# A change to a kernel

A Trainium2 kernel in Tile. Each change is traced through the code before it is run; then its result is given, and at the end why.

## The inputs

From the reference program:

~~~python
kernel_name = 'mk_hybrid_d1_jaxref_r4_5aaeb0'
~~~

The reference program's inputs, by name, type and shape:

~~~text
L0_attn_a_x: float32 [2, 2048, 256]
L0_attn_a_w_in: float32 [768, 256]
L0_attn_a_b_in: float32 [768]
L0_attn_a_w_out: float32 [256, 256]
L0_attn_a_b_out: float32 [256]
L0_attn_b_Wq: float32 [256, 256]
L0_attn_b_bq: float32 [256]
L0_attn_b_Wk: float32 [256, 256]
L0_attn_b_bk: float32 [256]
L0_attn_b_Wv: float32 [256, 256]
L0_attn_b_bv: float32 [256]
L0_attn_b_temperature: float32 [16, 1, 1]
L0_ffn_W_fc: float32 [1024, 256]
L0_ffn_W_proj: float32 [256, 1024]
~~~

## The kernel

This version passes the check below.

~~~python
from contextlib import ExitStack
import concourse.bass as bass
import concourse.tile as tile
from concourse import mybir
from concourse.masks import make_identity
from concourse._compat import with_exitstack
F32 = mybir.dt.float32
BF16 = mybir.dt.bfloat16
AF = mybir.ActivationFunctionType
ALU = mybir.AluOpType
AX = mybir.AxisListType
PSUM = bass.MemoryType.PSUM
DRAM = bass.MemoryType.DRAM
P = 128
NB = 2
T = 2048
D = 256
H = 16
DH = 16
F = 1024
EPS = 1e-5
UB = 2
NU = NB * T // (UB * P)
GROUPS = [2] * 7 + [1, 1]
PR, PM, PO = 3, 1, 1
SB, XR, STK, XS, QB = 7, 7, 6, 2, 3
RATIO = 0.56
RATE = (0.43, 1.15), (0.65, 1.5), (0.6, 1.15)
CAP = 0.85, 2.3
LATE = 4, 6, 8
G_NORM, G_T, G_H, G_STAGE, G_LOAD, G_EVAC = 4, 2, 3, 4, 8, 0
LOG = 0
@with_exitstack
def hybrid_kernel(ctx: ExitStack, tc: tile.TileContext, x, wq, wk, wv, bq, bk, bv, wo, bo,
                  Wq, bq2, Wk, bk2, Wv, bv2, temp, wfc, wproj, out):
    nc = tc.nc
    V, S, G, PE = nc.vector, nc.scalar, nc.gpsimd, nc.tensor
    cp = ctx.enter_context(tc.tile_pool(name="const", bufs=1))
    sp = ctx.enter_context(tc.tile_pool(name="s", bufs=1))
    gp = ctx.enter_context(tc.tile_pool(name="g", bufs=1))
    dp = ctx.enter_context(tc.tile_pool(name="d", bufs=1, space=DRAM))
    pr = ctx.enter_context(tc.tile_pool(name="pr", bufs=PR, space=PSUM))
    pm = ctx.enter_context(tc.tile_pool(name="pm", bufs=PM, space=PSUM))
    po = ctx.enter_context(tc.tile_pool(name="po", bufs=PO, space=PSUM))
    ident = cp.tile([P, P], F32, name="ident")
    make_identity(nc, ident)
    mhalf = cp.tile([P, 4], F32, name="mhalf")
    G.memset(mhalf, -0.5)
    def wload(w, n, name, eng=nc.sync):
        k = w.shape[0] // P
        t = cp.tile([P, k, n], F32, name=name)
        eng.dma_start(t, w.rearrange("(k p) n -> p k n", p=P))
        return t
    def colbias(b, name):
        t = cp.tile([P, 2], F32, name=name)
        nc.sync.dma_start(t, b.rearrange("(m p) -> p m", p=P))
        return t
    def rowbias(bs, name):
        t = cp.tile([P, len(bs) * D], F32, name=name)
        for i, b in enumerate(bs):
            nc.sync.dma_start(t[:, i * D:(i + 1) * D], b.partition_broadcast(P))
        return t
    xf = x.rearrange("b t d -> (b t) d")
    of = out.rearrange("b t d -> (b t) d")
    x0 = [sp.tile([P, 2, 4, D], F32, tag="s", bufs=SB, name=f"x0_{i}") for i in range(2)]
    for gl in range(4):
        (nc.sync, S)[gl % 2].dma_start(x0[gl // 2][:, gl % 2], xf[gl * 512:(gl + 1) * 512, :].rearrange(
            "(t p) d -> p t d", p=P))
    wk_s, wq_s = wload(wk, D, "wk_s"), wload(wq, D, "wq_s")
    bk_s, bq_s = colbias(bk, "bk_s"), colbias(bq, "bq_s")
    wv_s = wload(wv, D, "wv_s", S)
    bv_s = rowbias([bv], "bv_s")
    wo_s = wload(wo, D, "wo_s", S)
    bo_s = rowbias([bo], "bo_s")
    wfc_s = wload(wfc, F, "wfc_s", S)
    wproj_s = wload(wproj, D, "wproj_s", S)
    wkv_s = cp.tile([P, 2, 2 * D], F32, name="wkv_s")
    S.dma_start(wkv_s[:, :, 0:D], Wk.rearrange("(k p) n -> p k n", p=P))
    S.dma_start(wkv_s[:, :, D:2 * D], Wv.rearrange("(k p) n -> p k n", p=P))
    wq2_s = wload(Wq, D, "wq2_s", S)
    bkv_s = rowbias([bk2, bv2], "bkv_s")
    bq2_s = colbias(bq2, "bq2_s")
    ntemp = cp.tile([P, H], F32, name="ntemp")
    nc.sync.dma_start(ntemp, temp.rearrange("h a b -> (h a b)").partition_broadcast(P))
    G.tensor_scalar(ntemp, ntemp, -1.0, 1.0, ALU.mult, ALU.mult)
    qk_d = [dp.tile([2, H, 3, DH, T], BF16, name=f"qk_d{b}") for b in range(NB)]
    v_d = dp.tile([NB * T, D], F32, name="v_d")
    st, sb, xrs, hid, ys, made = {}, {}, {}, {}, {}, set()
    at = [None, None]
    hot = [True]
    def vec():
        return V if hot[0] else G
    def add(out, a, b):
        vec().tensor_tensor(out, a, b, ALU.add)
    def rows_of(dram, blk, nb):
        return dram[blk * P:(blk + nb) * P, :].rearrange("(t p) d -> p t d", p=P)
    def norm(X, xh, nb, nm):
        st_ = gp.tile([P, 4, 6], F32, tag="st", bufs=2, name=f"st_{nm}")
        mv = gp.tile([P, 4, 2], F32, tag="mv", bufs=2, name=f"mv_{nm}")
        rs = gp.tile([P, 2, 4], F32, tag="rs", bufs=2, name=f"rs_{nm}")
        for t in range(nb):
            V.bn_stats(st_[:, t, :], X[:, t, :])
        for t in range(nb):
            V.bn_aggr(mv[:, t, :], st_[:, t, :])
        G.tensor_scalar(rs[:, 0, 0:nb], mv[:, 0:nb, 1], EPS, 1.0, ALU.add, ALU.mult)
        G.tensor_tensor(rs[:, 1, 0:nb], rs[:, 0, 0:nb], mhalf[:, 0:nb], ALU.pow)
        G.tensor_scalar(rs[:, 0, 0:nb], mv[:, 0:nb, 0], -1.0, 1.0, ALU.mult, ALU.mult)
        for t in range(nb):
            vec().tensor_scalar(xh[:, t, :], X[:, t, :], rs[:, 0, t:t + 1], rs[:, 1, t:t + 1], ALU.add, ALU.mult)
    def psum(nm):
        return pm.tile([P, 512], F32, tag="pm", name=f"ps_{nm}")
    def early_psum(nm):
        return po.tile([P, 512], F32, tag="po", name=f"ps_{nm}")
    def transposed(xh, xT, nm):
        yield .44, 0, "oc", G_NORM
        ps = psum(f"t{nm}").rearrange("p (c t) -> p c t", c=2)
        for c in range(2):
            for t in range(UB):
                PE.transpose(ps[:, c, t * P:(t + 1) * P], xh[:, t, c * P:(c + 1) * P], ident)
        S.copy(xT, ps)
    def unit_norm(X, nm):
        yield 0, 2.8, "", 0
        xh = gp.tile([P, UB, D], F32, tag="xa", bufs=XS, name=f"xh_{nm}")
        norm(X, xh, UB, nm)
        xT = gp.tile([P, 2, UB * P], F32, tag="xT", bufs=XS, name=f"xT_{nm}")
        yield from transposed(xh, xT, nm)
        return xT
    def split(src, nm, eng):
        parts = gp.tile([P, 3, 512], BF16, tag="parts", bufs=2, name=f"parts_{nm}")
        rem = gp.tile([P, 512], F32, tag="rem", bufs=1, name=f"rem_{nm}")
        eng.tensor_scalar(parts[:, 0, :], src, 1.0, 1.0, ALU.mult, ALU.mult)
        eng.tensor_tensor(rem, src, parts[:, 0, :], ALU.subtract)
        eng.tensor_scalar(parts[:, 1, :], rem, 1.0, 1.0, ALU.mult, ALU.mult)
        eng.tensor_tensor(parts[:, 2, :], rem, parts[:, 1, :], ALU.subtract)
        return parts
    def proj_qk(b, t0, i, m, xT, eng, pool=psum):
        w, bb = ((wk_s, bk_s), (wq_s, bq_s))[i]
        nm = f"qk{b}_{t0}_{m}_{i}"
        for c in range(2):
            yield .86, 3.6 * c, "oc"[c], 0
            if c == 0:
                ps = pool(nm)
            PE.matmul(ps[:, 0:512], w[:, c, m * P:(m + 1) * P], xT[:, c, :], start=(c == 0), stop=(c == 1))
        qf = gp.tile([P, 512], F32, tag="qf", bufs=2, name=f"qf_{nm}")
        S.activation(qf, ps[:, 0:512], AF.Identity, bias=bb[:, m:m + 1])
        parts = split(qf, nm, eng)
        for r in range(3):
            nc.sync.dma_start(qk_d[b][i, m * 8:(m + 1) * 8, r, :, t0 * P:t0 * P + 512], parts[:, r, :])
        made.add((b, t0, i, m))
    def by_unit(nm, xT, w, cost, pool=psum):
        for t in range(UB):
            yield .86, cost * t, "oc"[t], 0
            if t == 0:
                ps = pool(nm)
            for c in range(2):
                PE.matmul(ps[:, t * D:(t + 1) * D], xT[:, c, t * P:(t + 1) * P], w[:, c, :],
                          start=(c == 0), stop=(c == 1))
        return ps
    def plus(ps, bias, nm):
        t = gp.tile([P, UB, D], F32, tag="qf", bufs=2, name=f"pl_{nm}")
        S.copy(t.rearrange("p t d -> p (t d)"), ps)
        add(t, t, bias.unsqueeze(1).to_broadcast([P, UB, D]))
        return t
    def proj_v(b, t0, xT, pool=psum):
        for i in range(2):
            blk = b * (T // P) + t0 + UB * i
            ps = yield from by_unit(f"v{blk}", xT[:, :, i * UB * P:(i + 1) * UB * P], wv_s, 1.2, pool)
            nc.sync.dma_start(rows_of(v_d, blk, UB), plus(ps, bv_s, f"v{blk}"))
            made.add(blk)
    def prep_a(b, t0):
        xT = gp.tile([P, 2, 512], F32, tag="xT4", bufs=1, name=f"xTa_{b}_{t0}")
        for i in range(2):
            yield 0, 2.8, "", 0
            blk = b * (T // P) + t0 + UB * i
            X = gp.tile([P, UB, D], F32, tag="xa", bufs=XS, name=f"xa_{blk}")
            nc.sync.dma_start(X, rows_of(xf, blk, UB))
            norm(X, X, UB, f"a{blk}")
            yield from transposed(X, xT[:, :, i * UB * P:(i + 1) * UB * P], f"a{blk}")
        for i in range(2):
            for m in range(2):
                yield from proj_qk(b, t0, i, m, xT, G)
        yield from proj_v(b, t0, xT)
    def rest_a(xT0):
        for t0 in range(0, 16, 4):
            yield from proj_qk(0, t0, 0, 1, xT0[t0 // 4], G, early_psum)
        for t0 in range(0, 16, 4):
            for m in range(2):
                if (t0, m) != (0, 0):
                    yield from proj_qk(0, t0, 1, m, xT0[t0 // 4], G, early_psum)
            yield from proj_v(0, t0, xT0[t0 // 4], early_psum)
    def row_pair(rows, scale, nm, out=None):
        ma = sp.tile([P, 2, 2], F32, tag="ma", bufs=4, name=f"ma_{nm}")
        s2 = []
        for r, (lhsT, rhs, total) in enumerate(rows):
            s_ = sp.tile([P, T], F32, tag="s", bufs=SB, name=f"s_{nm}_{r}")
            s2.append(s_)
            for hf in range(2):
                ps = pr.tile([P, 1024], F32, tag="pr", name=f"psr_{nm}_{r}_{hf}")
                for c in range(2):
                    at[0] = PE.matmul(ps[:, c * 512:(c + 1) * 512], lhsT,
                                      rhs[:, hf * 1024 + c * 512:hf * 1024 + (c + 1) * 512], start=True, stop=True)
                at[1] = V.tensor_scalar(s_[:, hf * 1024:(hf + 1) * 1024], ps, scale, ma[:, r, 0:1] if hf else None,
                                        ALU.mult, ALU.min, accum_out=ma[:, r, hf:hf + 1])
                if hf == 0:
                    yield
            S.activation(s_, s_, AF.Exp, bias=ma[:, r, 1:2], scale=-1.0, accum_out=total)
            if r == 1 and out:
                out(s2)
            yield
    def load_rep_inner(dst, src):
        nc.sync.dma_start(dst[0:96], src.unsqueeze(0).to_broadcast([2] + list(src.shape)))
        nc.sync.dma_start(dst[96:128], src[0:32])
    def load_rep_outer(dst, src):
        for p, reps in enumerate((3, 3, 2)):
            nc.sync.dma_start(dst[48 * p:48 * p + 16 * reps],
                              src[16 * p:16 * (p + 1)].unsqueeze(0).to_broadcast([reps, 16, src.shape[1]]))
    def attn_a(u0, nu):
        b, t0, nb = u0 * UB // (T // P), u0 * UB % (T // P), nu * UB
        R = gp.tile([P, 4, H], F32, tag="R", bufs=3, name=f"R_{u0}")
        for i in range(nu):
            st[u0 + i] = R[:, i * UB:(i + 1) * UB]
        rows = []
        for h in range(H):
            need([(b, t, 0, h // 8) for t in range(0, 16, 4)] + [(b, t0 // 4 * 4, 1, h // 8)])
            kst = sp.tile([P, T], BF16, tag="stk", bufs=STK, name=f"kst_{u0}_{h}")
            load_rep_inner(kst, qk_d[b][0, h].rearrange("r d t -> (r d) t"))
            qst = sp.tile([P, 512], BF16, tag="qst", bufs=3, name=f"qst_{u0}_{h}")
            load_rep_outer(qst[:, 0:nb * P],
                           qk_d[b][1, h].rearrange("r d t -> (r d) t")[:, t0 * P:(t0 + nb) * P])
            for t in range(nb):
                rows.append((qst[:, t * P:(t + 1) * P], kst, R[:, t, h:h + 1]))
                if len(rows) == 2:
                    yield from row_pair(rows, -0.25, f"a{u0}_{h}_{t}")
                    rows = []
    def post_a(u):
        yield 0, 1.6, "", 0
        blk = u * UB
        need([blk])
        R = st[u]
        ri = gp.tile([P, UB, H], F32, tag="ri", bufs=2, name=f"ri_{u}")
        V.reciprocal(ri, R)
        vec().tensor_tensor(ri, ri, R, ALU.mult)
        o = gp.tile([P, UB, D], F32, tag="xa", bufs=XS, name=f"o_{u}")
        nc.sync.dma_start(o, rows_of(v_d, blk, UB))
        xr = xrs[u] = gp.tile([P, UB, D], F32, tag="xr", bufs=XR, name=f"xr_{u}")
        nc.sync.dma_start(xr, rows_of(xf, blk, UB))
        for t in range(UB):
            ov = o[:, t, :].rearrange("p (h d) -> p h d", d=DH)
            vec().tensor_tensor(ov, ov, ri[:, t, :].unsqueeze(2).to_broadcast([P, H, DH]), ALU.mult)
        posted.add(u)
        oT = gp.tile([P, 2, UB * P], F32, tag="xT", bufs=XS, name=f"oT_{u}")
        yield from transposed(o, oT, f"o{u}")
        ps = yield from by_unit(f"o{u}", oT, wo_s, 2.3)
        add(xr, xr, plus(ps, bo_s, f"o{u}"))
    def ffn_in(u, k, job):
        nm = f"{k}_{u}"
        xT = yield from unit_norm(xrs[u], f"f{nm}")
        h = hid[u] = gp.tile([P, F // P, UB * P], F32, tag=f"h{job.has['h']}", bufs=1, name=f"h_{nm}")
        for f in range(0, F // P, 2):
            for i in range(2):
                yield .86, 1.24 * i, "oc"[i], 0 if f else G_T
                if i == 0:
                    ps = psum(f"h{nm}_{f}")
                for c in range(2):
                    PE.matmul(ps[:, i * 256:(i + 1) * 256], wfc_s[:, c, (f + i) * P:(f + i + 1) * P], xT[:, c, :],
                              start=(c == 0), stop=(c == 1))
            rl = gp.tile([P, 512], F32, tag="rl", bufs=2, name=f"rl_{nm}_{f}")
            S.activation(rl, ps, AF.Relu)
            vec().tensor_tensor(h[:, f:f + 2, :].rearrange("p f t -> p (f t)"), rl, rl, ALU.mult)
    def ffn_out(u, k, job):
        nm, h = f"{k}_{u}", hid[u]
        for t in range(UB):
            for f in range(F // P):
                if f % 2 == 0:
                    flags = "o" if (t, f) == (0, 0) else "c" if (t, f) == (1, 6) else ""
                    yield .86, 0, flags, G_H if flags == "o" else 0
                    if flags == "o":
                        ps = psum(f"y{nm}")
                PE.matmul(ps[:, t * D:(t + 1) * D], h[:, f, t * P:(t + 1) * P], wproj_s[:, f, :],
                          start=(f == 0), stop=(f == F // P - 1))
        y = ys[u] = gp.tile([P, 512], F32, tag=f"y{job.has['k']}", bufs=1, name=f"y_{nm}")
        S.copy(y, ps)
    def spikes(u, k, job):
        nm, y = f"{k}_{u}", ys[u]
        acc, mem, spk = (gp.tile([P, 512], F32, tag=f"{a}{job.has['k']}", bufs=1, name=f"{a}_{nm}")
                         for a in ("acc", "mem", "spk"))
        for i in range(5):
            yield 0, 5.5 if i else 1.5, "", 0 if i else 2
            if i == 0:
                vec().tensor_scalar(acc, y, 1.0, None, ALU.is_gt)
                continue
            before, last = (mem, spk) if i > 1 else (y, acc)
            if hot[0]:
                V.scalar_tensor_tensor(mem, before, 0.9, y, ALU.mult, ALU.add)
            else:
                G.tensor_scalar(mem, before, 0.9, 1.0, ALU.mult, ALU.mult)
                add(mem, mem, y)
            vec().tensor_tensor(mem, mem, last, ALU.subtract)
            vec().tensor_scalar(spk, mem, 1.0, None, ALU.is_gt)
            add(acc, acc, spk)
        yield 0, 1.7, "", 0
        vec().tensor_scalar(acc, acc, 0.2, 1.0, ALU.mult, ALU.mult)
        xv = xrs[u].rearrange("p t d -> p (t d)")
        add(xv, xv, acc)
    def prep_b(u):
        xT = yield from unit_norm(xrs[u], f"b{u}")
        kv_d = []
        for t in range(UB):
            nm = f"b{u}_{t}"
            for c in range(2):
                yield .86, 5.3 * c, "oc"[c], 0 if t else G_T
                if c == 0:
                    ps = psum(f"kv{nm}")
                PE.matmul(ps, xT[:, c, t * P:(t + 1) * P], wkv_s[:, c, :], start=(c == 0), stop=(c == 1))
            kv = gp.tile([P, 512], F32, tag="qf", bufs=2, name=f"kv_{nm}")
            S.copy(kv, ps)
            add(kv, kv, bkv_s)
            hd = (u * UB + t) % H
            vec().tensor_scalar(kv[:, 0:D], kv[:, 0:D], ntemp[:, hd:hd + 1], 1.0, ALU.mult, ALU.mult)
            parts = split(kv, nm, vec())
            kd = dp.tile([2, 3, P, D], BF16, tag="kvd", bufs=12, name=f"kvd_{nm}")
            for i in range(2):
                nc.sync.dma_start(kd[i].rearrange("r p d -> p r d"), parts[:, :, i * D:(i + 1) * D])
            kv_d.append(kd)
        qT = gp.tile([P, 2, UB * P], F32, tag="qT", bufs=QB, name=f"qT_{u}")
        for m in range(2):
            yield .86, 0, "oc"[m], 0
            if m == 0:
                ps = psum(f"q2{u}").rearrange("p (m t) -> p m t", m=2)
            for c in range(2):
                PE.matmul(ps[:, m, :], wq2_s[:, c, m * P:(m + 1) * P], xT[:, c, :], start=(c == 0), stop=(c == 1))
        for m in range(2):
            S.activation(qT[:, m, :], ps[:, m, :], AF.Identity, bias=bq2_s[:, m:m + 1])
        sb[u] = kv_d, qT
    def attn_b(u):
        for t in range(UB):
            yield from attn_b_block(u, t)
    def attn_b_block(u, t):
        kv_d, qT = sb[u]
        xr = xrs[u]
        nm = f"{u}_{t}"
        kst = sp.tile([P, T], BF16, tag="stk", bufs=STK, name=f"kb_{nm}")
        vst = sp.tile([P, T], BF16, tag="stk", bufs=STK, name=f"vb_{nm}")
        rows = kv_d[t].rearrange("i r (d j) c -> i (r d) (j c)", d=DH)
        load_rep_outer(kst, rows[0])
        load_rep_inner(vst, rows[1])
        acc = po.tile([P, 512], F32, tag="po", name=f"po_{nm}")
        rr = sp.tile([P, 2 * 8], F32, tag="rr", bufs=2, name=f"rr_{nm}")
        ri = sp.tile([P, 2 * 8], F32, tag="rri", bufs=2, name=f"rri_{nm}")
        qs = sp.tile([P, 17, DH], F32, tag="qs", bufs=2, name=f"qs_{nm}")
        G.memset(qs[:, 0, :], 0.0)
        qb = qT[:, :, t * P:(t + 1) * P].rearrange("p m (d j) -> p m d j", j=8)
        def outs(j, e2):
            def scaled():
                V.reciprocal(ri[:, 2 * j:2 * j + 2], rr[:, 2 * j:2 * j + 2])
                G.tensor_tensor(qs[:, 2 * j + 1:2 * j + 3, :], qb[:, :, :, j],
                                ri[:, 2 * j:2 * j + 2].unsqueeze(2).to_broadcast([P, 2, DH]), ALU.mult)
            def product(r):
                w = qs[:, 2 * j + r:2 * j + r + 2, :].rearrange("p u d -> p (u d)")
                for c in range(4):
                    ins = PE.matmul(acc[32 * c:32 * (c + 1), :], w, e2[r][:, c * 512:(c + 1) * 512],
                                    start=(j == 0 and r == 0), stop=(j == 7 and r == 1))
                    if c == 0:
                        paced(ins)
            later(LATE[0], scaled)
            later(LATE[1], lambda: product(0))
            later(LATE[2], lambda: product(1))
            if j == 7:
                later(LATE[2] + 1, last)
        def last():
            ob = gp.tile([P, 512], F32, tag="ob", bufs=1, name=f"ob_{nm}")
            S.copy(ob, acc)
            od = dp.tile([DH, T], F32, tag="od", bufs=4, name=f"od_{nm}")
            for c in range(4):
                nc.sync.dma_start(od[:, c * 512:(c + 1) * 512], ob[32 * c + DH:32 * c + 2 * DH, :])
            ot = gp.tile([P, D], F32, tag="ot", bufs=2, name=f"ot_{nm}")
            nc.sync.dma_start(ot, od.rearrange("d (j c) -> (d j) c", c=D))
            add(xr[:, t, :], xr[:, t, :], ot)
            if t == UB - 1:
                start_ffn2(u)
        for j in range(8):
            yield from row_pair([(kst[:, (2 * j + r) * P:(2 * j + r + 1) * P], vst,
                                  rr[:, 2 * j + r:2 * j + r + 1]) for r in range(2)], 1.0,
                                f"b{nm}_{j}", lambda e2, j=j: outs(j, e2))
    def store(u):
        yield 0, 0, "", 0
        nc.sync.dma_start(rows_of(of, u * UB, UB), xrs[u])
        stored.add(u)
    xTh = [gp.tile([P, 2, 2, 512], F32, tag=f"h{i}", bufs=1, name=f"xT0_{i}") for i in range(2)]
    xT0 = [xTh[gl // 2][:, gl % 2] for gl in range(4)]
    def wide(nm):
        return pr.tile([P, 1024], F32, tag="pr", name=f"ps_{nm}")
    for gl in range(4):
        X = x0[gl // 2][:, gl % 2]
        hot[0] = False
        norm(X, X, 4, f"a0_{gl}")
        hot[0] = True
        ps = wide(f"t0_{gl}")
        for c in range(2):
            for t in range(4):
                PE.transpose(ps[:, c * 512 + t * P:c * 512 + (t + 1) * P], X[:, t, c * P:(c + 1) * P], ident)
        S.copy(xT0[gl].rearrange("p c t -> p (c t)"), ps)
        for i in range(2 if gl == 0 else 1):
            for _ in proj_qk(0, 4 * gl, i, 0, xT0[gl], V, wide):
                pass
    hot[0] = False
    half = [0]
    budget = [0, 0]
    bank = [None, 0]
    jobs, due = [], []
    posted, stored, b_done, ready_b = set(), set(), set(), {}
    free = {"x": list(range(XS)), "h": [], "k": [0, 1]}
    spare = {"x": XS - 1, "h": 1, "k": 2}
    class Job:
        def __init__(self, rank, stages, own_bank=False):
            self.rank, self.stages, self.own_bank = rank, stages, own_bank
            self.has, self.gen, self.next, self.last, self.busy = {}, None, None, half[0], False
        def can_take(self, kinds):
            return all(free[k] and (self.rank[0] == 0 or spare[k] > 0) for k in kinds)
        def count(self, k, n):
            if self.rank[0]:
                spare[k] += n
        def peek(self):
            while not self.busy and self.next is None and self.stages:
                if self.gen is None:
                    stage, takes, _, when = self.stages[0]
                    if when and not when() or not self.can_take(takes):
                        return None
                    for k in takes:
                        self.has[k] = free[k].pop(0)
                        self.count(k, -1)
                    self.gen = stage(self)
                self.advance()
            return self.next
        def advance(self):
            self.next, self.busy = None, True
            self.next = next(self.gen, None)
            self.busy = False
            if self.next is None:
                for k in self.stages[0][2]:
                    free[k].append(self.has.pop(k))
                    self.count(k, 1)
                self.gen = None
                self.stages.pop(0)
                self.last = half[0]
        def may(self):
            pe, pool, flags, gap = self.next
            return not (half[0] < self.last + gap or pe and budget[0] <= 0 or pool and budget[1] <= 0
                        or "o" in flags and not self.own_bank and (bank[0] is not None or half[0] < bank[1]))
        def step(self):
            pe, pool, flags, _ = self.next
            budget[0] -= pe
            budget[1] -= pool
            self.last = half[0]
            if not self.own_bank:
                if "o" in flags:
                    bank[0] = self
                if "c" in flags:
                    bank[:] = None, half[0] + G_EVAC
            if at[0] is None:
                self.advance()
            else:
                with tc.issue_after(at[0].ins):
                    self.advance()
    def work(steps=1 << 30):
        going = True
        while going and steps > 0:
            going = False
            for job in sorted(jobs, key=lambda j: j.rank):
                if job.peek() is None:
                    if not job.stages:
                        jobs.remove(job)
                    continue
                if job.may():
                    job.step()
                    steps -= 1
                    going = True
                    break
    def need(what):
        while not all(w in made for w in what):
            saved = list(budget)
            budget[:] = 1e9, 1e9
            half[0] += 100
            if bank[0] is not None:
                bank[0].peek()
                bank[0].step()
            else:
                job = min((j for j in jobs if j.rank[0] == 1), key=lambda j: j.rank)
                if job.peek() is None or not job.may():
                    work(1)
                else:
                    job.step()
            half[0] -= 100
            budget[:] = saved
    def ffn(u, k):
        return [(lambda job: ffn_in(u, k, job), "xh", "x", None),
                (lambda job: ffn_out(u, k, job), "k", "h", None),
                (lambda job: spikes(u, k, job), "", "k", None)]
    def stage2(u):
        def ready(job):
            ready_b[u] = half[0] + G_LOAD
            return iter(())
        jobs.append(Job((0, u), [(lambda job: post_a(u), "x", "x", lambda: u < XR or u - XR in stored)] + ffn(u, 1)
                        + [(lambda job: prep_b(u), "x", "x", lambda: u < QB or u - QB in b_done),
                           (ready, "", "", None)]))
    def start_ffn2(u):
        b_done.add(u)
        jobs.append(Job((2, u), ffn(u, 2) + [(lambda job: store(u), "", "", None)]))
    def early(job):
        yield from rest_a(xT0)
        free["h"] += [0, 1]
    def paced(ins):
        tc.add_manual_dep(ins.ins, at[1].ins.name, mybir.DependencyInfo(
            mybir.DependencyClass.Sync, mybir.DependencyReason.DATA), reason="turn")
    def later(k, f):
        due.append((half[0] + k, f))
    def flush():
        for e in sorted((e for e in due if e[0] <= half[0]), key=lambda e: e[0]):
            due.remove(e)
            e[1]()
    jobs.append(Job((1, 0), [(early, "", "", None)], own_bank=True))
    for t0 in range(0, 16, 4):
        jobs.append(Job((1, 1 + t0), [(lambda job, t0=t0: prep_a(1, t0), "x", "x", None)]))
    starts = [sum(GROUPS[:i]) for i in range(len(GROUPS))]
    a_g = b_u = 0
    gen_a = gen_b = gen = None
    credit = 0
    while b_u < NU:
        if half[0] % 4 == 0:
            if gen_b is None and ready_b.get(b_u, 1 << 30) <= half[0]:
                gen_b = attn_b(b_u)
            if gen_a is None and a_g < len(GROUPS) and (a_g < 3 or starts[a_g - 2] - 1 in posted):
                gen_a = attn_a(starts[a_g], GROUPS[a_g])
            if gen_a is not None and gen_b is not None:
                credit += RATIO
                gen = gen_b if credit >= 1 else gen_a
                credit -= credit >= 1
            else:
                gen = gen_b or gen_a
        if gen is not None and next(gen, 0) == 0:
            if gen is gen_b:
                gen_b = None
                b_u += 1
            else:
                gen_a = None
                for i in range(GROUPS[a_g]):
                    stage2(starts[a_g] + i)
                a_g += 1
            continue
        half[0] += 1
        flush()
        rate = RATE[2 if a_g == 0 else 0 if a_g < len(GROUPS) else 1]
        for i in range(2):
            budget[i] = min(budget[i] + rate[i], CAP[i])
        if LOG:
            print(half[0], "B" if gen is gen_b else "A" if gen_a else "-", a_g, b_u, [(j.rank, j.next, len(j.stages)) for j in jobs], free, [round(x, 1) for x in budget])
        work()
    while due:
        half[0] += 1
        flush()
    hot[0] = True
    while jobs:
        half[0] += 1
        budget[:] = 1e9, 1e9
        work()
_INS = ["x", "wq", "wk", "wv", "bq", "bk", "bv", "wo", "bo", "Wq", "bq2", "Wk", "bk2", "Wv", "bv2", "temp",
        "wfc", "wproj"]
def kernel(L0_attn_a_x, L0_attn_a_w_in, L0_attn_a_b_in, L0_attn_a_w_out, L0_attn_a_b_out, L0_attn_b_Wq,
           L0_attn_b_bq, L0_attn_b_Wk, L0_attn_b_bk, L0_attn_b_Wv, L0_attn_b_bv, L0_attn_b_temperature,
           L0_ffn_W_fc, L0_ffn_W_proj):
    import numpy as np
    import concourse.bacc as bacc
    from concourse.bass_utils import run_bass_kernel_spmd
    w = np.asarray(L0_attn_a_w_in).reshape(H, 3, DH, D)
    b = np.asarray(L0_attn_a_b_in).reshape(H, 3, DH)
    arrays = {
        "x": L0_attn_a_x,
        "wq": w[:, 0].reshape(D, D).T, "wk": w[:, 1].reshape(D, D).T, "wv": w[:, 2].reshape(D, D).T,
        "bq": b[:, 0].reshape(D), "bk": b[:, 1].reshape(D), "bv": b[:, 2].reshape(D),
        "wo": np.asarray(L0_attn_a_w_out).T, "bo": L0_attn_a_b_out,
        "Wq": L0_attn_b_Wq, "bq2": L0_attn_b_bq, "Wk": L0_attn_b_Wk, "bk2": L0_attn_b_bk,
        "Wv": L0_attn_b_Wv, "bv2": L0_attn_b_bv, "temp": L0_attn_b_temperature,
        "wfc": np.asarray(L0_ffn_W_fc).T, "wproj": np.asarray(L0_ffn_W_proj).T,
    }
    nc = bacc.Bacc("TRN2", target_bir_lowering=False, num_devices=1)
    ins, args = {}, []
    for name in _INS:
        a = np.ascontiguousarray(arrays[name])
        ins[f"in_{name}"] = a
        args.append(nc.dram_tensor(f"in_{name}", a.shape, mybir.dt.from_np(a.dtype), kind="ExternalInput").ap())
    args.append(nc.dram_tensor("out_0", (NB, T, D), F32, kind="ExternalOutput").ap())
    with tile.TileContext(nc, schedule_with_timeline_sim=True) as tc:
        hybrid_kernel(tc, *args)
    r = run_bass_kernel_spmd(nc, [ins], core_ids=[0])
    return r.results[0]["out_0"]
~~~

## The check

Each version is built for the chip and then run in the instruction-level simulator with its race detector on. The run must end, and the outputs must be finite and agree with the reference within bounds. A version can fail by a data race, a semaphore race, a deadlock, NaN or inf, wrong values, a read of memory that it has not written, or a refusal by the build. The simulator fills memory that was never written with NaN and refuses most reads of bytes that still belong to an earlier tile. Tile gives a tile its slot at its first write; tiles of one tag take their slots in the order in which the code first writes them, while other ready work may be reordered; a deadlock over slots is found when the kernel is built.

## Change 1, to the kernel above

~~~diff
--- before.py
+++ after.py
@@ -21,14 +21,14 @@
 EPS = 1e-5
 UB = 2
 NU = NB * T // (UB * P)
-GROUPS = [2] * 7 + [1, 1]
+GROUPS = [1] * 2 + [2] * 6 + [1] * 2
 PR, PM, PO = 3, 1, 1
-SB, XR, STK, XS, QB = 7, 7, 6, 2, 3
-RATIO = 0.56
-RATE = (0.43, 1.15), (0.65, 1.5), (0.6, 1.15)
+SB, XR, STK, XS, QB = 7, 6, 5, 3, 2
+RATIO = 0.54
+RATE = (0.36, 1.15), (0.65, 1.5), (0.6, 1.15)
 CAP = 0.85, 2.3
-LATE = 4, 6, 8
-G_NORM, G_T, G_H, G_STAGE, G_LOAD, G_EVAC = 4, 2, 3, 4, 8, 0
+LATE = 5, 7, 9
+G_NORM, G_T, G_H, G_STAGE, G_LOAD, G_EVAC = 4, 2, 3, 4, 8, 2
 LOG = 0
 @with_exitstack
 def hybrid_kernel(ctx: ExitStack, tc: tile.TileContext, x, wq, wk, wv, bq, bk, bv, wo, bo,
@@ -118,11 +118,15 @@
             for t in range(UB):
                 PE.transpose(ps[:, c, t * P:(t + 1) * P], xh[:, t, c * P:(c + 1) * P], ident)
         S.copy(xT, ps)
-    def unit_norm(X, nm):
-        yield 0, 2.8, "", 0
-        xh = gp.tile([P, UB, D], F32, tag="xa", bufs=XS, name=f"xh_{nm}")
+    def tokens(job, nm):
+        return gp.tile([P, UB, D], F32, tag=f"xa{job.has['x']}", bufs=1, name=f"x_{nm}")
+    def channels(job, nm):
+        return gp.tile([P, 2, UB * P], F32, tag=f"xT{job.has['x']}", bufs=1, name=f"xT_{nm}")
+    def unit_norm(X, nm, job):
+        yield 0, 2.8, "", G_STAGE
+        xh = tokens(job, nm)
         norm(X, xh, UB, nm)
-        xT = gp.tile([P, 2, UB * P], F32, tag="xT", bufs=XS, name=f"xT_{nm}")
+        xT = channels(job, nm)
         yield from transposed(xh, xT, nm)
         return xT
     def split(src, nm, eng):
@@ -167,12 +171,12 @@
             ps = yield from by_unit(f"v{blk}", xT[:, :, i * UB * P:(i + 1) * UB * P], wv_s, 1.2, pool)
             nc.sync.dma_start(rows_of(v_d, blk, UB), plus(ps, bv_s, f"v{blk}"))
             made.add(blk)
-    def prep_a(b, t0):
+    def prep_a(b, t0, job):
         xT = gp.tile([P, 2, 512], F32, tag="xT4", bufs=1, name=f"xTa_{b}_{t0}")
         for i in range(2):
             yield 0, 2.8, "", 0
             blk = b * (T // P) + t0 + UB * i
-            X = gp.tile([P, UB, D], F32, tag="xa", bufs=XS, name=f"xa_{blk}")
+            X = tokens(job, f"a{blk}")
             nc.sync.dma_start(X, rows_of(xf, blk, UB))
             norm(X, X, UB, f"a{blk}")
             yield from transposed(X, xT[:, :, i * UB * P:(i + 1) * UB * P], f"a{blk}")
@@ -191,22 +195,22 @@
     def row_pair(rows, scale, nm, out=None):
         ma = sp.tile([P, 2, 2], F32, tag="ma", bufs=4, name=f"ma_{nm}")
         s2 = []
-        for r, (lhsT, rhs, total) in enumerate(rows):
-            s_ = sp.tile([P, T], F32, tag="s", bufs=SB, name=f"s_{nm}_{r}")
-            s2.append(s_)
-            for hf in range(2):
+        for hf in range(2):
+            for r, (lhsT, rhs, total) in enumerate(rows):
+                if hf == 0:
+                    s2.append(sp.tile([P, T], F32, tag="s", bufs=SB, name=f"s_{nm}_{r}"))
+                s_ = s2[r]
                 ps = pr.tile([P, 1024], F32, tag="pr", name=f"psr_{nm}_{r}_{hf}")
                 for c in range(2):
                     at[0] = PE.matmul(ps[:, c * 512:(c + 1) * 512], lhsT,
                                       rhs[:, hf * 1024 + c * 512:hf * 1024 + (c + 1) * 512], start=True, stop=True)
                 at[1] = V.tensor_scalar(s_[:, hf * 1024:(hf + 1) * 1024], ps, scale, ma[:, r, 0:1] if hf else None,
                                         ALU.mult, ALU.min, accum_out=ma[:, r, hf:hf + 1])
-                if hf == 0:
-                    yield
-            S.activation(s_, s_, AF.Exp, bias=ma[:, r, 1:2], scale=-1.0, accum_out=total)
-            if r == 1 and out:
-                out(s2)
-            yield
+                if hf == 1:
+                    S.activation(s_, s_, AF.Exp, bias=ma[:, r, 1:2], scale=-1.0, accum_out=total)
+                if (r, hf) == (1, 1) and out:
+                    out(s2)
+                yield
     def load_rep_inner(dst, src):
         nc.sync.dma_start(dst[0:96], src.unsqueeze(0).to_broadcast([2] + list(src.shape)))
         nc.sync.dma_start(dst[96:128], src[0:32])
@@ -232,15 +236,15 @@
                 if len(rows) == 2:
                     yield from row_pair(rows, -0.25, f"a{u0}_{h}_{t}")
                     rows = []
-    def post_a(u):
-        yield 0, 1.6, "", 0
+    def post_a(u, job):
+        yield 0, 1.6, "", G_STAGE
         blk = u * UB
         need([blk])
         R = st[u]
         ri = gp.tile([P, UB, H], F32, tag="ri", bufs=2, name=f"ri_{u}")
         V.reciprocal(ri, R)
         vec().tensor_tensor(ri, ri, R, ALU.mult)
-        o = gp.tile([P, UB, D], F32, tag="xa", bufs=XS, name=f"o_{u}")
+        o = tokens(job, f"o{u}")
         nc.sync.dma_start(o, rows_of(v_d, blk, UB))
         xr = xrs[u] = gp.tile([P, UB, D], F32, tag="xr", bufs=XR, name=f"xr_{u}")
         nc.sync.dma_start(xr, rows_of(xf, blk, UB))
@@ -248,13 +252,13 @@
             ov = o[:, t, :].rearrange("p (h d) -> p h d", d=DH)
             vec().tensor_tensor(ov, ov, ri[:, t, :].unsqueeze(2).to_broadcast([P, H, DH]), ALU.mult)
         posted.add(u)
-        oT = gp.tile([P, 2, UB * P], F32, tag="xT", bufs=XS, name=f"oT_{u}")
+        oT = channels(job, f"o{u}")
         yield from transposed(o, oT, f"o{u}")
         ps = yield from by_unit(f"o{u}", oT, wo_s, 2.3)
         add(xr, xr, plus(ps, bo_s, f"o{u}"))
     def ffn_in(u, k, job):
         nm = f"{k}_{u}"
-        xT = yield from unit_norm(xrs[u], f"f{nm}")
+        xT = yield from unit_norm(xrs[u], f"f{nm}", job)
         h = hid[u] = gp.tile([P, F // P, UB * P], F32, tag=f"h{job.has['h']}", bufs=1, name=f"h_{nm}")
         for f in range(0, F // P, 2):
             for i in range(2):
@@ -302,8 +306,8 @@
         vec().tensor_scalar(acc, acc, 0.2, 1.0, ALU.mult, ALU.mult)
         xv = xrs[u].rearrange("p t d -> p (t d)")
         add(xv, xv, acc)
-    def prep_b(u):
-        xT = yield from unit_norm(xrs[u], f"b{u}")
+    def prep_b(u, job):
+        xT = yield from unit_norm(xrs[u], f"b{u}", job)
         kv_d = []
         for t in range(UB):
             nm = f"b{u}_{t}"
@@ -500,8 +504,8 @@
         def ready(job):
             ready_b[u] = half[0] + G_LOAD
             return iter(())
-        jobs.append(Job((0, u), [(lambda job: post_a(u), "x", "x", lambda: u < XR or u - XR in stored)] + ffn(u, 1)
-                        + [(lambda job: prep_b(u), "x", "x", lambda: u < QB or u - QB in b_done),
+        jobs.append(Job((0, u), [(lambda job: post_a(u, job), "x", "x", lambda: u < XR or u - XR in stored)] + ffn(u, 1)
+                        + [(lambda job: prep_b(u, job), "x", "x", lambda: u < QB or u - QB in b_done),
                            (ready, "", "", None)]))
     def start_ffn2(u):
         b_done.add(u)
@@ -520,7 +524,7 @@
             e[1]()
     jobs.append(Job((1, 0), [(early, "", "", None)], own_bank=True))
     for t0 in range(0, 16, 4):
-        jobs.append(Job((1, 1 + t0), [(lambda job, t0=t0: prep_a(1, t0), "x", "x", None)]))
+        jobs.append(Job((1, 1 + t0), [(lambda job, t0=t0: prep_a(1, t0, job), "x", "x", None)]))
     starts = [sum(GROUPS[:i]) for i in range(len(GROUPS))]
     a_g = b_u = 0
     gen_a = gen_b = gen = None
~~~

### Trace

1. Hunks in order.
 - Constants: ten `GROUPS`, XR 7→6, STK 6→5, XS 2→3, QB 3→2, later `LATE`, a slower first `RATE`, `G_EVAC` 0→2.
 - `tokens`/`channels`: tags `xa{i}` and `xT{i}`, one buffer each, with i from `job.has['x']`. They replace the tags `xa` and `xT`.
 - `prep_a`, `post_a`, `prep_b` and `unit_norm` receive `job`; `G_STAGE` gaps are added.
 - `row_pair`: half loop outside, row loop inside (tags `s`, `pr`, `ma`).

2. Space. `xa` and `xT` tiles are 2·256·4 = 2048 B per partition, so XS adds 4 KiB. XR gives back 2 KiB, STK 4 KiB and QB 2 KiB. The net is 4 KiB less.

3. `GROUPS` sums to 1+1+12+1+1 = 16 = NU. The starts are 0,1,2,4,6,8,10,12,14,15. Group u0=1 has t0=2, nb=2 and needs the query block at 0. Group u0=15 has t0=14 and needs block 12. No group crosses unit 8, the batch boundary. `R` has three buffers, and group a_g waits for `starts[a_g - 2] - 1 in posted`, the last unit of group a_g−3. Jobs u and u+1 step in rank order, so that unit posts last.

4. `row_pair`. Is `ma[:, r, 0:1]` written before its use? The hf=0 pass writes it for both rows, and hf=1 reads it later. Exp of row r follows both halves of that row. There are still four yields per pair, so the `half[0] % 4` switching holds.

5. `s` slots. A B pair occupies halves h..h+3, with `out` called at h+3. Product 0 is issued at h+10 and product 1 at h+12, both in `flush` before that half's segment. At h+9 the live tiles are those of three pairs, 6 of 7. The eighth tile comes at h+13, after product 0 has been written into the code. No slot waits on a later instruction.

6. `po`, one buffer. The last pair of a block copies out in `last` at h+13. The next block's first product is at (h+7)+7 = h+14. The copy comes first.

7. STK=5: attn_a keeps one `stk` live and attn_b two. QB=2: `u - QB in b_done` is set in `start_ffn2`, after the last `scaled` read `qT`. XR=6: `u - XR in stored` follows the store. These limits agree with their guards.

8. New tags. `has['x']` is held until a stage ends, and the index goes back to `free` only after the stage's reads are issued. Within `prep_a`, the second `X` on the same tag follows the transposes of the first. The private tags are sound.

9. What else did XS bound? `spare = {"x": XS - 1, ...}` was 1 and is now 2. `can_take` lets a rank-1 job in while `spare[k] > 0`. Before, one `prep_a` could be open; now two can. `prep_a` still has `tag="xT4", bufs=1`. Does the second one write `xT4` before the first has issued its last read?

10. First trips, jobs (1,1) and (1,5), rate (0.6, 1.15).
 - Half 1: budget .6/1.15. The early job opens (PE −.26), (1,1) does norm 0 (pool −1.65), and (1,5) takes its x but finds pool ≤ 0.
 - Half 3: early closes, pool −2.95.
 - Half 5: PE .33, pool −.65. (1,1) is past `G_NORM` and transposes, the first write of its `xT4`.
 
 Pool was never left for (1,5) in between. After that (1,1) has priority for its norm 1, so (1,5)'s norm 0 comes later and its gap expires later. From then on (1,1)'s yields carry gap 0 and it holds or wins the bank each time. This pair stays ordered.

11. Middle trip, when (1,1) ends at half f.
 - Its x returns and `spare["x"]` is 1, so (1,9) can enter. Its norm 0 costs only pool.
 - (1,5) meanwhile sits before transpose 0, held until f+2 by `bank[:] = None, half[0] + G_EVAC` and by PE at .36 per half. Pool refills at 1.15.
 - So (1,9) readily does norm 0 before (1,5) does transpose 0 (half c) and norm 1 (half d ≥ c).
 - (1,5) is then barred until d+4 by `G_NORM`. (1,9), whose own gap ran from earlier, may transpose once half ≥ c+2 and PE > 0. After c the PE budget is above −.44, and two halves add .72. The bank is free at c+2.
 - Unless a rank-0 job takes that PE turn, (1,9) runs `S.copy(xT, ps)` into its `xT4` here.

12. Consequence. The slot of the single `xT4` still belongs to (1,5), whose second half-write and all projection reads are written later in the code. The copy of (1,9) waits for them. Those later steps need a `pm` tile, PM=1, and that bank is held by (1,9)'s transposes until its copy runs. The copy waits for (1,5), and (1,5) waits for the copy. The Trainium skill gives ScalarE a strict FIFO queue, so later ACT work sits behind the copy too.

13. Can something else always prevent it? `need` forces the lowest rank-1 job, which orders the jobs, but it acts only when a result is missing. Group u0=8, the first to need batch 1, starts after at least 64+64+3·128 = 512 halves. Rank-0 jobs win PE when eligible, yet in gaps and in `spikes` they use none. The 9→13 handover repeats the same window. Closure depends on exact budget values, which cannot be run out to that half by hand.

14. Weighing. Values, shapes, row order and the other slot guards hold. The fault is two `prep_a` jobs sharing the one-buffer `xT4`, exposed by XS−1 = 2 at the handovers. It is likely rather than proven on this schedule. The forecast is a slot deadlock found at the build.

Verdict before the run: it deadlocks (chance of passing: 30 in 100).

### Result

The version deadlocked.

~~~text
DeadlockException: Deadlock detected!
Tile qs_1_0_3476 (needed by I-3477, InstMemset from kernel.py::355) is waiting for a slot of tag 'qs' of pool 's' (bufs=2); all of that tag's slots are held by qs_0_0_2273, qs_0_1_2801.
Tile xr_6_8663 (needed by I-8664, InstDMACopy from kernel.py::250) is waiting for a slot of tag 'xr' of pool 'g' (bufs=6); all of that tag's slots are held by xr_0_1115, xr_1_1839, xr_2_3761, xr_3_3771, xr_4_6022, xr_5_6056.
Tile x_o2_3759 (needed by I-3760, InstDMACopy from kernel.py::248) is waiting for a slot of tag 'xa2' of pool 'g' (bufs=1); all of that tag's slots are held by x_a26_1885.
Tile xTa_1_8_1490 (needed by I-1713, InstTensorCopy from kernel.py::120) is waiting for a slot of tag 'xT4' of pool 'g' (bufs=1); all of that tag's slots are held by xTa_1_4_339.
Tile ps_to1_1879 (needed by I-1880, InstMatmult from kernel.py::119) is waiting for a slot of tag 'pm' of pool 'pm' (bufs=1); all of that tag's slots are held by ps_ta24_1708.
Tile x_b0_1941 (needed by I-1952, InstTensorScalarPtr from kernel.py::109) is waiting for a slot of tag 'xa0' of pool 'g' (bufs=1); all of that tag's slots are held by x_o1_1837.
Tile qst_2_10_2662 (needed by I-2663, InstDMACopy from kernel.py::219) is waiting for a slot of tag 'qst' of pool 's' (bufs=3); all of that tag's slots are held by qst_2_7_2230, qst_2_8_2372, qst_2_9_2496.
If the tiles on a line above must be live at the same time, raise bufs= for their tag or give some of them another tag.
  line 596, in kernel: with tile.TileContext(nc, schedule_with_timeline_sim=True) as tc:
~~~

## Trying a fix

Steps 11 and 12 found this fault: `xTa_1_8_1490`, needed by I-1713, waits for `xT4` held by `xTa_1_4_339`, while `ps_ta24_1708` holds `pm`. XS=3 admits two `prep_a` jobs, so each needs its own `xT4` buffer. A second buffer preserves that overlap and the traced code order.

~~~diff
--- before.py
+++ after.py
@@ -173,5 +173,5 @@
             made.add(blk)
     def prep_a(b, t0, job):
-        xT = gp.tile([P, 2, 512], F32, tag="xT4", bufs=1, name=f"xTa_{b}_{t0}")
+        xT = gp.tile([P, 2, 512], F32, tag="xT4", bufs=2, name=f"xTa_{b}_{t0}")
         for i in range(2):
             yield 0, 2.8, "", 0
~~~

`spare` bounds open `prep_a` jobs at two, so a third tile is written only after one job has issued its last reads. The extra buffer costs 2·512·4 = 4096 B per partition, exactly the 4 KiB the change saved, so the total equals that of the passing kernel. The job order stays as traced. The other waits look like consequences of this one; a later slot fault hidden behind it remains the main risk. Chance of passing: 86 in 100.

The patched version passed the check.

The pass confirms that a second `xT4` buffer ends the deadlock; the patched version was not run on a chip. The patch cures the fault and keeps the change whole, with the overlap of two `prep_a` jobs, but gives up the 4 KiB per partition that the change had saved. Holding these jobs to one at a time, at `spare` or `can_take`, is another place to mend. No further slot fault appeared.

## Why change 1 failed

The deciding rule is slot order: by the check's statement, tiles of a tag are first written in code order; and a one-buffer slot stays with its tile until the last access. A job that holds the single `pm` tile must therefore not need, before it can release that tile, a slot whose holder still needs `pm`. In the earlier kernel XS=2 made `spare["x"]` 1, so one `prep_a` ended before the next began.

On a chip. The build stops while the instructions are being ordered, so no program exists and nothing reaches a chip.

The trace in hindsight. Step 9 decided it: `spare["x"]` at 2 against a one-buffer `xT4`. Steps 11 and 12 then followed the right jobs into the right cycle.

Recounted and holding: 16 units, the 512 halves, 4 KiB less space, 6 of 7 `s` tiles, and budgets .33 and −.65 at half 5.

Step 12, "so later ACT work sits behind the copy too", is false here: the copy has not been placed on a queue, and Tile may reorder other ready work. The cycle does not need it.

The result settles the doubt in steps 13 and 14, "likely rather than proven": (1,9) did overtake (1,5). The messages do not give the exact half, and that the `G_NORM` gap was the window remains likely. The patched version changes only the buffer count, so the same overtaking is still traced and no longer closes a cycle.

To carry over. When a change raises a constant that also limits how many generator jobs run at once, list every tag those jobs share that has fewer buffers than the jobs can need at once. Then check that no job can hold a slot, such as the only PSUM tile here, while it waits for another slot whose holder needs the first.
